# A change to a kernel

A Trainium2 kernel in raw Bass. Each change is traced through the code before it is run; then its result is given, and at the end why.

## The inputs

From the reference program:

~~~python
kernel_name = 'mk_conv_preact_d4_conv_nchw384_r4_a704d7'
~~~

The reference program's inputs, by name, type and shape:

~~~text
x: float32 [16, 96, 16, 16]
L0_conv_qkv_w: float32 [288, 96]
L0_conv_qkv_b: float32 [288]
L0_conv_proj_w: float32 [96, 96]
L0_conv_proj_b: float32 [96]
L0_conv_rpb_table: float32 [225, 12]
L0_conv_rel_index: int32 [64, 64]
L1_conv_w_qkv: float32 [96, 1152]
L1_conv_w_out: float32 [384, 96]
L1_conv_b_out: float32 [96]
L1_conv_pos_emb: float32 [15, 15]
L2_conv_w_dw: float32 [96, 1, 3, 3]
L2_conv_w_pw: float32 [96, 96, 1, 1]
L3_conv_q_w: float32 [96, 96]
L3_conv_q_gamma: float32 [96]
L3_conv_q_beta: float32 [96]
L3_conv_q_mean: float32 [96]
L3_conv_q_var: float32 [96]
L3_conv_k_w: float32 [96, 96]
L3_conv_k_gamma: float32 [96]
L3_conv_k_beta: float32 [96]
L3_conv_k_mean: float32 [96]
L3_conv_k_var: float32 [96]
L3_conv_v_w: float32 [96, 96]
L3_conv_v_gamma: float32 [96]
L3_conv_v_beta: float32 [96]
L3_conv_v_mean: float32 [96]
L3_conv_v_var: float32 [96]
L3_conv_p_w: float32 [96, 96]
L3_conv_p_gamma: float32 [96]
L3_conv_p_beta: float32 [96]
L3_conv_p_mean: float32 [96]
L3_conv_p_var: float32 [96]
~~~

## The kernel

This version passes the check below. Parts that the changes do not touch are left out, as marked.

~~~python
from contextlib import ExitStack
import numpy as np
import concourse.bass as bass
from concourse import mybir
F32 = mybir.dt.float32
BF16 = mybir.dt.bfloat16
I32 = mybir.dt.int32
ALU = mybir.AluOpType
ACT = mybir.ActivationFunctionType
AX = mybir.AxisListType
B, C, SIDE = 16, 96, 16
T = SIDE * SIDE
WIN, WT, NW = 8, 64, 4
HEADS, NP, NU, NH = 12, 3, 2, 2
# ... lines 15 to 24 left out
PAIR_COLS = 2 * WT
CONSTS = {}
_at = 0
for _name, _n in (("ident", 128), ("qmask0", NP), ("kmask0", NH), ("kmask1", NH), ("group_mean", C), ("ones", 128),
                  ("head_blocks", C), ("masks", 2 * WT), ("rows", 2), ("minus_half", 1), ("perm", NW * WT)):
# ... lines 30 to 32 left out
def constants():
    c = np.zeros((128, N_CONST), np.float32)
    p = np.arange(128)
    def put(name, value, rows=128):
        a, b = CONSTS[name]
        c[:rows, a:b] = value
    put("ident", np.eye(128))
    put("qmask0", (p[:, None] % 64 // (NH * HD0) == np.arange(NP)) * np.float32(HD0 ** -0.5))
# ... lines 41 to 43 left out
    put("group_mean", (ch[:, None] // GROUP == ch[None] // GROUP) / np.float32(GROUP * T), C)
# ... lines 45 to 51 left out
        m[w % 2, :, w // 2] = (ud & (w % 2 == 1)) | (lr & (w // 2 == 1))
    put("masks", m.reshape(128, 2 * WT) * np.float32(NEG))
    perm = np.zeros((WT, NW, WT))
    for w in range(NW):
        src = tok // WIN * WIN + (tok % WIN + w // 2 * 4) % WIN
        perm[WT - 1 - src, w, tok] = 1
    put("perm", perm.reshape(WT, NW * WT), WT)
    put("minus_half", -0.5)
    put("rows", np.stack([p, p + REL_LO], 1))
    return c
class Attention:
    def __init__(self, n, hd):
        self.n, self.hd = n, hd
# ... lines 65 to 74 stand in the diff
        return [i for i, use in enumerate(self.plan) if use[0] == "v"][j if self.wide else 0]
    def rank(self, i):
        return sum((use[0] == "v") == (self.plan[i][0] == "v") for use in self.plan[:i])
class AttentionSems:
    def __init__(self, sem, n):
        self.xn_ready = sem(f"l{n}_xn_ready")
        self.qk_ready = sem(f"l{n}_qk_ready")
        self.v_ready = sem(f"l{n}_v_ready")
        self.evac_a = sem(f"l{n}_evac_a")
        self.evac_b = sem(f"l{n}_evac_b")
        self.scores_ready = sem(f"l{n}_scores_ready")
        self.scores_free = sem(f"l{n}_scores_free")
        self.biased = sem(f"l{n}_biased")
# ... lines 88 to 91 left out
        self.probsT_sb = sem(f"l{n}_probsT_sb")
        self.pv_done = sem(f"l{n}_pv_done")
        self.divided = sem(f"l{n}_divided")
        self.turned = sem(f"l{n}_turned")
        self.heads_sb = sem(f"l{n}_heads_sb")
        self.out_ready = sem(f"l{n}_out_ready")
        self.y_ready = sem(f"l{n}_y_ready")
        self.residual = sem(f"l{n}_residual")
def build(nc, a, out):
    ctx = ExitStack()
    with ctx:
        ctx.enter_context(nc.allow_non_contiguous_dma(reason="small weights and tables, loaded once"))
        def sb(name, shape, dt=F32):
            return ctx.enter_context(nc.sbuf_tensor(name, shape, dt))
        def sem(name):
            return ctx.enter_context(nc.semaphore(name))
# ... lines 108 to 115 stand in the diff
        x = sb("x", [C, B * T])
        cst = sb("cst", [128, N_CONST])
        def const(name, rows=128):
            lo, hi = CONSTS[name]
            return cst[0:rows, lo:hi]
        ident = const("ident")
        ones = const("ones")
        w0_raw = sb("w0_raw", [C, 3, C])
        w0T = sb("w0T", [128, 2 * 128 + C])
        b0_qk = sb("b0_qk", [128, 2])
        b0_q = sb("b0_q", [128, NP])
        b0_k = sb("b0_k", [128, NH])
# ... lines 128 to 139 left out
        p1 = sb("p1", [128, NP, C])
# ... lines 141 to 173 left out
        xn = [sb(f"xn{i}", [128, T]) for i in range(2)]
        q0 = [sb(f"q0_{i}", [128, NP, T]) for i in range(2)]
        k0 = [sb(f"k0_{i}", [128, NW, NH, WT]) for i in range(2)]
        v0 = [sb(f"v0_{i}", [128, NW, NP * NU, NH * (HD0 + 1)]) for i in range(2)]
        q1 = [sb(f"q1_{i}", [128, NP, T]) for i in range(2)]
        k1 = [sb(f"k1_{i}", [128, NP, NW, NH, WT]) for i in range(2)]
        v1 = [sb(f"v1_{i}", [128, NW, NP * NU, NH * (HD1 + 1)]) for i in range(2)]
        probs = [sb(f"probs{i}", [128, NU, NP * NH, WT]) for i in range(2)]
        row_max = [sb(f"row_max{i}", [128, NU, NP * NH]) for i in range(2)]
        probsT = [sb(f"probsT{i}", [128, NP * 128]) for i in range(4)]
        inv_sum = [sb(f"inv_sum{i}", [128, 2 * HEADS]) for i in range(2)]
        headsN = [sb(f"headsN{i}", [128, INNER]) for i in range(2)]
        heads0 = [sb(f"heads0_{i}", [128, T]) for i in range(2)]
        heads1 = [sb(f"heads1_{i}", [128, NP, T]) for i in range(2)]
        act_first_exp = sb("act_first_exp", [128, 1])
        y_attn = sb("y_attn", [C, T])
        pad = [sb(f"pad{i}", [C, SIDE + 2, 2, SIDE + 2]) for i in range(2)]
        conv = [sb(f"conv{i}", [C, 2 * SIDE, SIDE]) for i in range(2)]
        xn3 = sb("xn3", [C, 2 * T])
        spike_in = sb("spike_in", [128, 2 * T], BF16)
        relu3 = [sb(f"relu3_{i}", [C, 3, 2 * T]) for i in range(2)]
        qkv3 = [sb(f"qkv3_{i}", [C, 3, 2 * T], BF16) for i in range(2)]
        relu_a = sb("relu_a", [C, 2 * T])
        rounded_a = sb("rounded_a", [C, 2 * T])
        rounded = sb("rounded", [C, 2 * T])
# ... lines 199 to 202 left out
        spike_a = sb("spike_a", [128, 2 * T], BF16)
        y3 = sb("y3", [C, 2 * T])
        y_out = [sb(f"y_out{i}", [C, 2 * T]) for i in range(2)]
# ... lines 206 to 217 left out
        gn_step = sem("gn_step")
# ... lines 219 to 221 left out
        L0, L1 = Attention(0, HD0), Attention(1, HD1)
        L0.s, L1.s = AttentionSems(sem, 0), AttentionSems(sem, 1)
        N_X = 4
        def wait(eng, s, v):
            if not (isinstance(v, int) and v <= 0):
                return eng.wait_ge(s, v)
        def x_of(s, n=1):
            return x[:, bass.ds(s * T, n * T)]
# ... lines 230 to 233 left out
        def x_in_of(L, s):
            return (x_turned if L.wide else x)[:, bass.ds(s * T, T)]
# ... lines 236 to 239 left out
        def shifted_pieces(image_like, turned):
            half = WIN // 2
            rolled = turned.rearrange("c (b y x) -> c b y x", b=2, x=WIN)
            pieces = []
            for rows, rows_rolled in ((slice(half, SIDE), slice(0, SIDE - half)), (slice(0, half), slice(SIDE - half, SIDE))):
                lines = image_like.rearrange("c (y x) -> c y x", x=SIDE)[:, rows]
# ... lines 246 to 251 left out
        def _(sp):
# ... lines 253 to 255 left out
            for i in range(N_X):
                sp.dma_start(x[:, i * n * T:(i + 1) * n * T].rearrange("c (b t) -> c b t", t=T),
# ... lines 258 to 267 left out
        def first_loads():
            yield w0_raw[:, :, :], a["L0_conv_qkv_w"].rearrange("(t o) i -> o t i", o=C)
            bias_qk = a["L0_conv_qkv_b"].rearrange("(t p u e) -> u p e t", t=3, p=NP, u=NU)[:, :, :, 0:2]
            for u in range(NU):
                for p in range(NP + 1):
                    at_ = u * 64 + p * NH * HD0
                    yield b0_qk[at_:at_ + NH * HD0, :], bias_qk[u, p % NP]
# ... lines 275 to 277 left out
        def late_loads():
            yield w1[0:C, :], a["L1_conv_w_qkv"]
            yield p1[:, :, :], a["L1_conv_w_out"].rearrange("(p r) c -> r p c", p=NP)
# ... lines 281 to 299 left out
        zero_buffers = [w0T[:, :], p0T[C:, :], *(t[C:, :] for t in xn), *(t[C:, :] for t in heads0),
# ... lines 301 to 317 left out
        def dve_prepare(dve):
# ... lines 319 to 331 left out
            lo = CONSTS["rows"][0]
# ... lines 333 to 340 left out
            step(nc.vector.tensor_tensor(bias1[:, :, :], ps_mix[:, 0:2 * WT].rearrange("p (j k) -> p j k", j=2),
# ... lines 342 to 344 left out
            for u in range(NU):
                step(nc.vector.tensor_copy(
                    w0T[0:C, 0:256].rearrange("c (t u r) -> c u t r", t=2, u=NU)[:, u, :, 0:48].rearrange("c t (p e) -> c t p e", p=NP),
                    bank[0][0:C, 0:2 * C].rearrange("c (t p u e) -> c u t p e", t=2, p=NP, u=NU)[:, u]))
            step(nc.vector.tensor_copy(w0T[0:C, 256:], bank[0][0:C, 2 * C:3 * C]))
            dve.wait_ge(pe_prep, PE_P0)
            step(nc.vector.tensor_copy(p0T[0:C, :], bank[1][0:C, 0:C]))
# ... lines 352 to 355 left out
            def bias_banks(first, end):
                for i in range(first, end):
# ... lines 358 to 360 left out
                    src = bank[2 + i][0:WT, 0:n * 3 * HEADS].rearrange("q (k part g) -> q g k part", k=n, part=3)
# ... lines 362 to 382 left out
            w3 = bank[1][0:C, C:5 * C]
# ... lines 384 to 389 left out
            step(nc.vector.tensor_scalar(q_mean[:, 2:3], bank[0][0:C, 0:1], 1.0 / (C * C), 1e-5, ALU.mult, ALU.max))
# ... lines 391 to 401 left out
            step(nc.vector.tensor_copy(pwT[:, :], bank[0][0:C, C:2 * C]))
# ... lines 403 to 406 left out
        def pe_prepare(pe):
            pe.wait_ge(table_in, TABLE_IN)
            pe.wait_ge(pos_in, 16 * WIN)
            for w in range(NW):
                for yb in range(2):
                    for xb in range(2):
# ... lines 413 to 415 left out
                        last = nc.tensor.matmul(block44(ps_mix[c * WT:(c + 1) * WT, j * WT:(j + 1) * WT], yb, xb),
                                                const("perm", WT)[:, w * WT:(w + 1) * WT],
                                                block44(pos[:, :], yb, xb ^ (w // 2)), start=True, stop=True)
            last.then_inc(pe_prep, 1)
            pe.wait_ge(w_in, W_IN)
            for t in range(3):
                last = nc.tensor.transpose(bank[0][0:C, t * C:(t + 1) * C], w0_raw[:, t, :], ident[0:C, 0:C])
            last.then_inc(pe_prep, 1)
            nc.tensor.transpose(bank[1][0:C, 0:C], p0_raw[:, :], ident[0:C, 0:C]).then_inc(pe_prep, 1)
            pe.wait_ge(dve_prep, done["onehot"])
            for i, k0_ in enumerate(range(0, WT, BIAS_KEYS)):
# ... lines 427 to 429 left out
                for k in range(k0_, min(k0_ + BIAS_KEYS, WT)):
                    for t, n in ((0, REL_LO), (1, REL - REL_LO)):
                        sel = onehot[0:n, t, :].rearrange("r (q k) -> r q k", k=WT)[:, :, k]
                        last = nc.tensor.matmul(bank[2 + i][0:WT, (k - k0_) * 3 * HEADS:(k - k0_ + 1) * 3 * HEADS],
                                                sel, table_parts[0:n, t, :, :], start=(t == 0), stop=(t == 1))
                last.then_inc(pe_prep, 1)
            pe.wait_ge(dve_prep, done["pw_u"])
            nc.tensor.transpose(bank[0][0:C, C:2 * C], pw_u[:, :], ident[0:C, 0:C]).then_inc(pe_prep, 1)
        def pe_late_weights(pe):
            pe.wait_ge(dve_prep, done["pw_abs"])
            for j in range(4):
                last = nc.tensor.transpose(bank[1][0:C, (1 + j) * C:(2 + j) * C], w3_raw[:, j, :], ident[0:C, 0:C])
            last.then_inc(pe_prep, 1)
            nc.tensor.matmul(bank[0][0:C, 0:1], ones[0:C, 0:C], pw_abs[:, :], start=True, stop=True).then_inc(pe_prep, 1)
        STEPS = 8
        SPAN = T // 2
        HB = B // 2
        def gn_count(layer, half):
            return layer * 2 + half + 1
        def dve_stats(dve, layer, s, n=1):
            for j in range(n):
                nc.vector.bn_stats(stats[:, bass.ds((s + j) * 6, 6)], (x_turned if layer == 1 else x)[:, bass.ds((s + j) * T, T)]).then_inc(stat, 1)
        def dve_group_norm(dve, layer, half):
            n = [(gn_count(layer, half) - 1) * STEPS]
            def step(ins):
                n[0] += 1
                ins.then_inc(gn_step, 1)
                dve.wait_ge(gn_step, n[0])
            dve.wait_ge(stat, layer * B + (half + 1) * HB)
# ... lines 459 to 467 left out
            dve.wait_ge(gn_pe, gn_count(layer, half))
            step(nc.vector.tensor_scalar(gn_mean[:, of], ps_mix[0:C, 0:HB], float(SPAN), None, ALU.mult))
            step(nc.vector.tensor_scalar(gn_negmean[:, of], gn_mean[:, of], -1.0, None, ALU.mult))
            step(nc.vector.tensor_tensor(gn_m2[:, :], gn_mean[:, of], gn_mean[:, of], ALU.mult))
            step(nc.vector.tensor_tensor(gn_var[:, :], ps_mix[0:C, HB:2 * HB], gn_m2[:, :], ALU.subtract))
        def pool_group_norm(pool, layer, half):
            n = gn_count(layer, half)
            of = slice(half * HB, (half + 1) * HB)
            pool.wait_ge(gn_step, n * STEPS)
# ... lines 477 to 482 left out
        def gn_ready(eng, layer, half):
            eng.wait_ge(gn_done, 2 * gn_count(layer, half))
        def pe_group_norm(pe, layer, half):
            pe.wait_ge(gn_step, (gn_count(layer, half) - 1) * STEPS + 4)
            nc.tensor.matmul(ps_mix[0:C, 0:2 * HB], const("group_mean", C), gn_in[:, :], start=True, stop=True).then_inc(gn_pe, 1)
        def bank_of(L, parity, i):
            b = (i + parity * len(L.plan)) % 2
            before = sum(L.plan[j][2] for j in range(i) if (j + parity * len(L.plan)) % 2 == b)
            return b, before
        def evacs(L, parity):
            tot = [0, 0]
            for i, use in enumerate(L.plan):
                tot[(i + parity * len(L.plan)) % 2] += use[2]
            return tot
        def evac_before(L, s, parity, b):
            both = evacs(L, 0)[b] + evacs(L, 1)[b]
            if isinstance(s, int):
                return s // 2 * both + (evacs(L, 0)[b] if s % 2 else 0)
            return s.pair * both + (evacs(L, 0)[b] if parity else 0)
        class Sample:
            def __init__(self, pair, parity):
                self.pair, self.parity = pair, parity
            def __add__(self, n):
                return self.pair * 2 + (self.parity + n)
            __radd__ = __add__
            def __mul__(self, n):
                return self.pair * (2 * n) + self.parity * n
            __rmul__ = __mul__
            def shift(self, n):
                return Sample(self.pair + (self.parity + n) // 2, (self.parity + n) % 2)
        def moved(s, n):
            return s + n if isinstance(s, int) else s.shift(n)
        def parity(s):
            return s % 2 if isinstance(s, int) else s.parity
        def win_count(s, w):
            return s * NW + (w + 1)
# ... lines 519 to 522 left out
        def evacuated(eng, L, s, i):
            par = parity(s)
            b, before = bank_of(L, par, i)
            eng.wait_ge(evac_sem(L, par, i), evac_before(L, s, par, b) + before + L.plan[i][2])
        def pe_qkv(pe, L, s, i0, i1):
            par = parity(s)
            if i0 == 0:
                pe.wait_ge(L.s.xn_ready, s + 1)
            for i in range(i0, i1):
                kind, j, _ = L.plan[i]
                b, before = bank_of(L, par, i)
                wait(pe, evac_sem(L, par, i), evac_before(L, s, par, b) + before)
                o = ps_qkv[b]
                if kind != "v":
                    w = w1 if L.wide else w0T
                    for half in {"q": (0,), "k": (1,), "qk": (0, 1)}[kind]:
                        col = half * (INNER if L.wide else 128) + j * 128
                        last = nc.tensor.matmul(o[:, half * T:(half + 1) * T], w[:, col:col + 128], xn[par][:, :],
                                                start=True, stop=True)
                    last.then_inc(L.s.qk_ready, 1)
                    continue
                n = NP * NU * L.hd
                w_v = (w1[:, 2 * INNER:3 * INNER] if L.wide else w0T[:, 256:]).rearrange("i (g h d) -> i h g d", h=NH, d=L.hd)
                windows = range(2 * j, 2 * j + 2) if L.wide else range(NW)
                for at_, w in enumerate(windows):
                    for h in range(NH):
                        last = nc.tensor.matmul(o[h * WT:(h + 1) * WT, at_ * n:(at_ + 1) * n], xn[par][:, w * WT:(w + 1) * WT],
                                                w_v[:, h], start=True, stop=True)
                last.then_inc(L.s.v_ready, 1)
        def pe_scores(pe, L, s, j):
# ... lines 553 to 555 left out
            free = wait(pe, L.s.biased, pair_count(s, j - 1))
            if free is not None:
                free.then_inc(L.s.scores_free, 1)
            par = parity(s)
            for p in range(NP):
                for c in range(2):
                    w = 2 * j + c
                    for u in range(NU):
                        rows = slice(u * 64, (u + 1) * 64)
                        q = (q1 if L.wide else q0)[par][rows, p, w * WT:(w + 1) * WT]
                        k = k1[par][rows, p, w, :, :] if L.wide else k0[par][rows, w, :, :]
                        one = nc.tensor.matmul(ps_scores[c * WT:(c + 1) * WT, u, p * 128:(p + 1) * 128], q, k,
                                               start=True, stop=True)
                        if p == NP - 1 and c == 1:
# ... lines 570 to 578 stand in the diff
            par, n = parity(s), NH * (L.hd + 1)
            if L.wide:
                evacuated(pe, L, s, L.v_index(j))
                wait(pe, L.s.divided, pair_count(s, j - 1))
            elif j == 0:
                evacuated(pe, L, s, L.v_index(0))
                wait(pe, L.s.divided, s * 1)
            for g in range(NP * NU):
                p, u = g // NU, g % NU
                for c in range(2):
                    at_ = (0 if L.wide else j * NP * NU * n) + g * n
                    v = (v1 if L.wide else v0)[par][:, 2 * j + c, g, :]
                    last = nc.tensor.matmul(ps_heads[c * WT:(c + 1) * WT, at_:at_ + n],
                                            probsT[2 * j + u][:, p * 128 + c * WT:p * 128 + (c + 1) * WT], v,
                                            start=True, stop=True)
            last.then_inc(L.s.pv_done, 1)
        def head_count(L, s, j):
            return pair_count(s, j) if L.wide else s + 1
        def heads_before(L, s, j, n):
# ... lines 598 to 616 stand in the diff
                    last = nc.tensor.matmul(o, p1[:, p, :], heads1[parity(s)][:, p, :], start=(p == 0), stop=(p == NP - 1))
            else:
                last = nc.tensor.matmul(o, p0T[:, :], image_of_windows(heads0[parity(s)][:, :]), start=True, stop=True)
            last.then_inc(L.s.out_ready, 1)
        def act_norm(act, L, s):
            act.wait_ge(gn_done, 2 * gn_count(L.n, 0))
            if isinstance(s, int) and s < 2 and L.n:
                act.wait_ge(L0.s.v_ready, (B - 1 + s) * L0.v_uses)
            wait(act, L.s.v_ready, s * L.v_uses - L.v_uses)
            src = x_in_of(L, s) if L.wide else windows_of_image(x_in_of(L, s))
            dst = xn[parity(s)][0:C, :]
            nc.scalar.activation(dst if L.wide else dst.rearrange("c (b y x) -> c b y x", b=2, x=WIN), src, ACT.Identity,
                                 bias=gn_shift[:, bass.ds(s * 1, 1)],
                                 scale=gn_rstd[:, bass.ds(s * 1, 1)]).then_inc(L.s.xn_ready, 1)
# ... lines 631 to 644 stand in the diff
            wait(act, L.s.residual, s * 4)
            nc.scalar.activation(y_attn[:, :], ps_mix[0:C, 0:T], ACT.Identity,
                                 bias=(p1_b if L.wide else p0_b)[:, 0:1]).then_inc(L.s.y_ready, 1)
        def evac_q(eng, L, s, i, j, slot):
            par = parity(s)
            b, _ = bank_of(L, par, i)
            if L.wide:
                src, dst = ps_qkv[b][:, 0:T], q1[par][:, j, :]
                if eng == "act":
                    return nc.scalar.activation(dst, src, ACT.Copy, scale=HD1 ** -0.5)
                return nc.vector.tensor_scalar(dst, src, HD1 ** -0.5, None, ALU.mult)
            src, dst = ps_qkv[b][:, 0:T], q0[par][:, slot, :]
            lo = CONSTS["qmask0"][0] + slot
            scale, bias = cst[:, lo:lo + 1], b0_q[:, slot:slot + 1]
            if eng == "act":
                return nc.scalar.activation(dst, src, ACT.Identity, scale=scale, bias=bias)
            return nc.vector.tensor_scalar(dst, src, scale, bias, ALU.mult, ALU.add)
        def evac_k(eng, L, s, i, j, h):
            par = parity(s)
            b, _ = bank_of(L, par, i)
            src = by_window(ps_qkv[b][:, T:2 * T])
# ... lines 666 to 673 left out
            if eng == "act":
                return nc.scalar.activation(dst, src, ACT.Identity, scale=scale, bias=bias)
            return nc.vector.tensor_scalar(dst, src, scale, bias, ALU.mult, ALU.add)
        def evac_v(eng, L, s, i, j, h):
            par = parity(s)
            b, _ = bank_of(L, par, i)
            rows, n = slice(h * WT, (h + 1) * WT), (2 if L.wide else NW) * NP * NU
            src = ps_qkv[b][rows, 0:n * L.hd].rearrange("k (g d) -> k g d", d=L.hd)
            dst = (v1 if L.wide else v0)[par][rows, 2 * j:2 * j + (2 if L.wide else NW), :, h * (L.hd + 1):h * (L.hd + 1) + L.hd]
            dst = dst.rearrange("k w g d -> k (w g) d")
            return nc.scalar.copy(dst, src) if eng == "act" else nc.vector.tensor_copy(dst, src)
        def evacuate(eng, who, L, s, i, first=0, end=99):
            kind, j, _ = L.plan[i]
            if kind == "v":
                todo = [lambda h=h: evac_v(who, L, s, i, j, h) for h in range(NH)]
            else:
                todo = []
                if kind != "k":
                    todo += [lambda h=h: evac_q(who, L, s, i, j, h) for h in range(L.slots)]
                if kind != "q":
                    todo += [lambda h=h: evac_k(who, L, s, i, j, h) for h in range(NH)]
            if first == 0 and kind == "v":
                eng.wait_ge(L.s.v_ready, s * L.v_uses + (L.rank(i) + 1))
                wait(eng, L.s.pv_done, pair_count(s, -3))
            elif first == 0:
                eng.wait_ge(L.s.qk_ready, s * L.qk_uses + (L.rank(i) + 1))
# ... lines 700 to 706 stand in the diff
                dve.wait_ge(L0.s.transposed, win_count(B - 1, 2 * j + 1))
            scores = ps_scores[:, :, 0:NP * NH * WT]
            if L.wide:
                scores = scores.rearrange("r u (g k) -> r u g k", k=WT)
                out = probs[j][:, :, :, :]
                b = bias1[:, j, :].unsqueeze(1).unsqueeze(1).broadcast_to([128, NU, NP * NH, WT])
            else:
                out = probs[j][:, :, :, :].rearrange("r u (p h) k -> r u p (h k)", p=NP)
# ... lines 715 to 720 stand in the diff
        def dve_heads(dve, L, s, j):
            dve.wait_ge(L.s.pv_done, pair_count(s, j))
            wait(dve, L.s.turned, heads_before(L, s, j, 2))
            groups = HEADS if L.wide else 2 * HEADS
            src = ps_heads[:, 0:groups * (L.hd + 1)].rearrange("q (g d) -> q g d", g=groups)
            dst = head_buffer(L, s, j)[:, 0:groups * L.hd].rearrange("q (g d) -> q g d", g=groups)
            inv = inv_sum[j if L.wide else parity(s)][:, 0:groups]
            nc.vector.reciprocal(inv, src[:, :, L.hd]).then_inc(L.s.inverted, 1)
            dve.wait_ge(L.s.inverted, head_count(L, s, j))
            nc.vector.tensor_tensor(dst, src[:, :, 0:L.hd], inv.unsqueeze(2).broadcast_to([128, groups, L.hd]),
                                    ALU.mult).then_inc(L.s.divided, 1)
        def dve_new_x(dve, L, s):
            dve.wait_ge(L.s.residual, s * 4 + 4)
            dve_stats(dve, L.n + 1, s)
        def by_row(r):
            return r.unsqueeze(2).broadcast_to([128, NP * NH, WT])
        def pool_shift(pool, L, s, w):
            if w % 2 == 0:
                pool.wait_ge(L.s.maxed, pair_count(s, w // 2))
            unit = probs[w // 2][:, w % 2, :, :]
            nc.gpsimd.tensor_tensor(unit, unit, by_row(row_max[w // 2][:, w % 2, :]),
                                    ALU.subtract).then_inc(L.s.shifted, 1)
        def pool_residual(pool, L, s):
            pool.wait_ge(L.s.y_ready, s + 1)
            pool.wait_ge(gn_done, 2 * gn_count(L.n, 0))
            y = shifted_pieces(x_of(s), y_attn[:, :]) if L.wide else shifted_pieces(y_attn[:, :], x_in_of(L1, s))
            for (straight, turned), (old, new) in zip(y, shifted_pieces(x_of(s), x_in_of(L1, s))):
                if L.wide:
                    nc.gpsimd.tensor_tensor(old, turned, new, ALU.add).then_inc(L.s.residual, 1)
                else:
                    nc.gpsimd.tensor_tensor(new, straight, old, ALU.add).then_inc(L.s.residual, 1)
        def pair_at(s, j):
            return moved(s, j // 2), j % 2
        def pe_sample(pe, L, s, prev, nxt, nxt2):
            pe_scores(pe, L, s, 1)
            if prev:
# ... lines 757 to 770 stand in the diff
            if nxt and L.wide:
                pe_qkv(pe, L, moved(s, 1), L.v_index(1), L.v_index(1) + 1)
            pe_transpose(pe, L, s, 2)
# ... lines 774 to 819 stand in the diff
            for w in (2, 3):
                pool_shift(pool, L, s, w)
            if prev == 2:
                pool_residual(pool, L, moved(s, -2))
            if nxt:
                for w in (0, 1):
                    pool_shift(pool, L, moved(s, 1), w)
        def attention_loop(eng, L, body, half_norm):
            body(eng, L, 0, 0, True, True)
            if half_norm:
                half_norm(eng, L.n, 1)
            body(eng, L, 1, 1, True, True)
            if eng is nc.scalar:
                gn_ready(eng, L.n, 1)
            with eng.Fori(0, B // 2 - 2) as i:
                for par in range(2):
                    body(eng, L, Sample(i + 1, par), 2, True, True)
            if half_norm:
                half_norm(eng, L.n + 1, 0)
            body(eng, L, B - 2, 2, True, False)
# ... lines 840 to 860 stand in the diff
            if before:
                pe_values(pe, before, B - 1, 1)
            last_qk = L.qk_indices()[-1] + 1
            pe_qkv(pe, L, 0, 0, last_qk)
            if before:
# ... lines 866 to 872 stand in the diff
                evacuate(act, "act", L, 0, i)
# ... lines 874 to 880 stand in the diff
                dve_heads(dve, before, B - 1, 1)
            evacuate(dve, "dve", L, 0, L.v_index(0))
            dve_scores(dve, L, 0, 0)
            if L.wide:
                evacuate(dve, "dve", L, 0, L.v_index(1))
            if before:
                dve_new_x(dve, before, B - 2)
                dve_new_x(dve, before, B - 1)
        def pool_first(pool, L, before):
            if before:
                pool_residual(pool, before, B - 2)
            for w in (0, 1):
# ... lines 893 to 896 left out
        N2 = 2 * T
# ... lines 898 to 915 left out
        def act_pad(act, j, par):
            for k in range(2):
                s = j * 2 + k
                act.wait_ge(gn_done, 2 * gn_count(2, 0))
                nc.scalar.activation(pad[par][:, 1:SIDE + 1, k, 1:SIDE + 1], image(x_of(s)), ACT.Identity,
                                     bias=gn_shift[:, bass.ds(s, 1)], scale=gn_rstd[:, bass.ds(s, 1)]).then_inc(l2_norm, 1)
        def tap_of(par, t):
            rows = pad[par][:, :, :, :].rearrange("c y b x -> c (y b) x")
            return rows[:, t // 3 * 2:t // 3 * 2 + 2 * SIDE, t % 3:t % 3 + SIDE]
        DVE_TAPS = 9 - PE_TAPS
        def dve_depthwise(dve, j, par):
            dve.wait_ge(l2_norm, j * 2 + 2)
            wait(dve, l2_pw, j - 1)
# ... lines 929 to 936 left out
        def pe_pointwise(pe, j, par):
            pe.wait_ge(l2_norm, j * 2 + 2)
            wait(pe, l2_y, j - 1)
            o = bank[par][0:C, :].rearrange("c (y x) -> c y x", x=SIDE)
# ... lines 941 to 943 left out
            nc.tensor.matmul(bank[par][0:C, :], pwT[:, :], conv[par][:, :, :].rearrange("c y x -> c (y x)"),
                             start=False, stop=True).then_inc(l2_pw, 1)
        def act_l2_out(act, j, par):
            act.wait_ge(l2_pw, j + 1)
            wait(act, l2_res, j - 1)
            nc.scalar.copy(y_out[par][:, :].rearrange("c (b y x) -> c y b x", b=2, x=SIDE),
                           bank[par][0:C, :].rearrange("c (y b x) -> c y b x", b=2, x=SIDE)).then_inc(l2_y, 1)
        def pool_l2_residual(pool, j, par):
            pool.wait_ge(l2_y, j + 1)
            pool.wait_ge(gn_done, 2 * gn_count(2, 0))
# ... lines 954 to 957 left out
        def act_l2(act, j, par, nxt, nxt2):
            act_l2_out(act, j, par)
            if nxt2:
                act_pad(act, j + 2, par)
        def dve_l2(dve, j, par, nxt, nxt2):
            if nxt:
                dve_depthwise(dve, j + 1, 1 - par)
            if not (isinstance(j, int) and j == 0):
                dve_l2_stats(dve, j - 1)
            if not nxt:
                dve_l2_stats(dve, j)
        def pool_l2(pool, j, par, nxt, nxt2):
            pool_l2_residual(pool, j, par)
        def pe_l2(pe, j, par, nxt, nxt2):
            if nxt:
                pe_pointwise(pe, j + 1, 1 - par)
        l3 = {n: sem("l3_" + n) for n in ("norm", "spike_a0", "spike", "qkv", "relu", "round_a", "round",
                                          "turned", "turned_sb", "kv", "kv_step", "attn", "relu_a", "round_b",
# ... lines 976 to 978 left out
        def act_l3_norm(act, j, par):
            wait(act, l3["spike_a0"], j * 1)
            for k in range(2):
                s = j * 2 + k
                act.wait_ge(gn_done, 2 * gn_count(3, 0))
                nc.scalar.activation(xn3[:, k * T:(k + 1) * T], x_of(s), ACT.Relu, bias=gn_shift[:, bass.ds(s, 1)],
                                     scale=gn_rstd[:, bass.ds(s, 1)]).then_inc(l3["norm"], 1)
        def dve_l3_spike(dve, j, par):
# ... lines 987 to 989 left out
            wait(dve, l3["qkv"], j * 3)
            nc.vector.tensor_scalar(spike_in[0:C, :], rounded[:, :], ROUND, None, ALU.subtract).then_inc(l3["spike"], 1)
        def pe_l3_qkv(pe, j, par):
            pe.wait_ge(l3["spike"], j + 1)
            wait(pe, l3["relu"], j * 3)
            if isinstance(j, int) and j == 0:
                pe.wait_ge(l2_y, PAIRS)
            for i in range(3):
                for part in range(3):
                    last = nc.tensor.matmul(bank[i][0:C, :], w3_parts[:, part, i * C:(i + 1) * C], spike_in[:, :],
                                            start=(part == 0), stop=(part == 2))
                last.then_inc(l3["qkv"], 1)
        def act_l3_relu(act, j, par):
            for i in range(3):
                act.wait_ge(l3["qkv"], j * 3 + (i + 1))
                if i == 0:
                    wait(act, l3["round"], j * 3 - 3)
                nc.scalar.activation(relu3[par][:, i, :], bank[i][0:C, :], ACT.Relu, bias=bn_b[:, i:i + 1],
                                     scale=bn_s4[:, i:i + 1]).then_inc(l3["relu"], 1)
        def dve_l3_round(dve, j, par):
            for i in range(3):
# ... lines 1011 to 1013 left out
                if i == 0:
                    wait(dve, l3["attn"], j - 1)
                nc.vector.tensor_scalar(qkv3[par][:, i, :], relu3[par][:, i, :], ROUND, None, ALU.subtract).then_inc(l3["round"], 1)
        turned = bank[3][:, :].bitcast(BF16)[:, 0:8 * C].rearrange("t (k b c) -> t k b c", k=2, c=C)
        def pe_l3_turn(pe, j, par):
            pe.wait_ge(l3["round"], j * 3 + 3)
            wait(pe, l3["turned_sb"], j)
            for k in range(2):
                for b in range(4):
                    last = nc.tensor.transpose(turned[:, k, b, :], qkv3[par][:, 1 + k, b * 128:(b + 1) * 128], ident_b[:, :])
            last.then_inc(l3["turned"], 1)
        def act_l3_turn(act, j, par):
            act.wait_ge(l3["turned"], j + 1)
            wait(act, l3["kv"], j)
            nc.scalar.copy(kvT[:, :, :, :], turned).then_inc(l3["turned_sb"], 1)
        def pe_l3_kv(pe, j, par):
            pe.wait_ge(l3["turned_sb"], j + 1)
            wait(pe, l3["kv_step"], j * 4)
            for b in range(4):
                last = nc.tensor.matmul(bank[4][0:C, b // 2 * C:(b // 2 + 1) * C], kvT[:, 0, b, :], kvT[:, 1, b, :],
                                        start=(b % 2 == 0), stop=(b % 2 == 1))
            last.then_inc(l3["kv"], 1)
        def dve_l3_kv(dve, j, par):
# ... lines 1037 to 1042 left out
            step(nc.vector.tensor_tensor(kv[:, :, :], bank[4][0:C, 0:2 * C].rearrange("d (b e) -> d b e", b=2),
                                         const("head_blocks", C).unsqueeze(1).broadcast_to([C, 2, C]), ALU.mult))
            wait(dve, l3["attn"], j)
# ... lines 1046 to 1048 left out
        def pe_l3_attn(pe, j, par):
            pe.wait_ge(l3["kv_step"], j * 4 + 4)
            wait(pe, l3["relu_a"], j)
            for b in range(2):
                for part in range(2):
                    last = nc.tensor.matmul(bank[5][0:C, b * T:(b + 1) * T], kv_parts[:, part, b, :],
                                            qkv3[par][:, 0, b * T:(b + 1) * T], start=(part == 0), stop=(part == 1))
            last.then_inc(l3["attn"], 1)
        def act_l3_attn(act, j, par):
            act.wait_ge(l3["attn"], j + 1)
            wait(act, l3["round_b"], j)
            nc.scalar.activation(relu_a[:, :], bank[5][0:C, :], ACT.Relu, scale=ATTN_SCALE).then_inc(l3["relu_a"], 1)
        def dve_l3_attn(dve, j, par):
            dve.wait_ge(l3["relu_a"], j + 1)
            wait(dve, l3["spike_a"], j)
            nc.vector.tensor_scalar(rounded_a[:, :], relu_a[:, :], 4.0, ROUND, ALU.min, ALU.add).then_inc(l3["round_b"], 1)
            dve.wait_ge(l3["round_b"], j + 1)
            wait(dve, l3["proj"], j)
            nc.vector.tensor_scalar(spike_a[0:C, :], rounded_a[:, :], ROUND, None, ALU.subtract).then_inc(l3["spike_a"], 1)
        def pe_l3_proj(pe, j, par):
            pe.wait_ge(l3["spike_a"], j + 1)
            wait(pe, l3["y"], j)
            for part in range(3):
                last = nc.tensor.matmul(bank[6][0:C, :], w3_parts[:, part, 3 * C:4 * C], spike_a[:, :],
                                        start=(part == 0), stop=(part == 2))
            last.then_inc(l3["proj"], 1)
        def act_l3_proj(act, j, par):
            act.wait_ge(l3["proj"], j + 1)
            wait(act, l3["out"], j)
            nc.scalar.activation(y3[:, :], bank[6][0:C, :], ACT.Identity, bias=bn_b[:, 3:4],
                                 scale=bn_s4[:, 3:4]).then_inc(l3["y"], 1)
        def pool_l3_out(pool, j, par):
            pool.wait_ge(l3["y"], j + 1)
            wait(pool, stored[par], j * 8 - par * 8)
            pool.wait_ge(gn_done, 2 * gn_count(3, 0))
            nc.gpsimd.tensor_tensor(y_out[par][:, :], y3[:, :], x_pair(j), ALU.add).then_inc(l3["out"], 1)
        def sp_l3(sp, j, par, nxt, nxt2):
# ... lines 1086 to 1088 left out
        def pe_l3(pe, j, par, nxt, nxt2):
            pe_l3_attn(pe, j, par)
            if nxt:
                pe_l3_turn(pe, j + 1, 1 - par)
                pe_l3_kv(pe, j + 1, 1 - par)
            if nxt2:
                pe_l3_qkv(pe, j + 2, par)
            pe_l3_proj(pe, j, par)
        def act_l3(act, j, par, nxt, nxt2):
            if nxt2:
                act_l3_norm(act, j + 2, par)
            act_l3_attn(act, j, par)
            if nxt:
                act_l3_turn(act, j + 1, 1 - par)
            if nxt2:
                act_l3_relu(act, j + 2, par)
            act_l3_proj(act, j, par)
        def dve_l3(dve, j, par, nxt, nxt2):
            if nxt2:
                dve_l3_spike(dve, j + 2, par)
            dve_l3_attn(dve, j, par)
            if nxt:
                dve_l3_kv(dve, j + 1, 1 - par)
            if nxt2:
                dve_l3_round(dve, j + 2, par)
        def pool_l3(pool, j, par, nxt, nxt2):
            pool_l3_out(pool, j, par)
        @block.vector
        def _(dve):
# ... lines 1118 to 1124 left out
            dve_first(dve, L0, None)
            attention_loop(dve, L0, dve_sample, dve_group_norm)
            dve_first(dve, L1, L0)
            attention_loop(dve, L1, dve_sample, dve_group_norm)
            dve_heads(dve, L1, B - 1, 1)
            dve_depthwise(dve, 0, 0)
            dve_new_x(dve, L1, B - 2)
            dve_new_x(dve, L1, B - 1)
# ... lines 1133 to 1140 left out
        def _(pe):
# ... lines 1142 to 1149 left out
            pe_first(pe, L0, None)
            attention_loop(pe, L0, pe_sample, pe_attention_norm)
            pe_first(pe, L1, L0)
            attention_loop(pe, L1, pe_sample, pe_attention_norm)
            pe_values(pe, L1, B - 1, 1)
            pe_last(pe, L1)
# ... lines 1156 to 1163 left out
        def _(act):
            act.wait_ge(table_in, TABLE_IN)
            nc.scalar.activation(act_first_exp[:, :], cst[:, 0:1], ACT.Exp).then_inc(first_exp, 1)
            act.wait_ge(dve_prep, done["all"])
            act.wait_ge(late_in, LATE_IN)
            act_first(act, L0, None)
            attention_loop(act, L0, act_sample, None)
            act_first(act, L1, L0)
            attention_loop(act, L1, act_sample, None)
            act_last(act, L1)
# ... lines 1174 to 1189 left out
        def _(pool):
# ... lines 1191 to 1200 left out
            pool_first(pool, L0, None)
            attention_loop(pool, L0, pool_sample, pool_group_norm)
            pool_first(pool, L1, L0)
            attention_loop(pool, L1, pool_sample, pool_group_norm)
            for s in (B - 2, B - 1):
                pool_residual(pool, L1, s)
# ... lines 1207 to 1227 left out
~~~

## The check

Each version is built for the chip and then run in the instruction-level simulator with its race detector on. The run must end, and the outputs must be finite and agree with the reference within bounds. A version can fail by a data race, a semaphore race, a deadlock, NaN or inf, wrong values, a read of memory that it has not written, or a refusal by the build. The simulator fills memory that was never written with NaN and refuses most reads of bytes that still belong to an earlier tile.

## Change 1, to the kernel above

~~~diff
--- before.py
+++ after.py
@@ -65,10 +65,9 @@
         self.wide = hd == HD1
         self.slots = 1 if self.wide else NP
         self.plan = [("qk", 0, 3), ("qk", 1, 3), ("v", 0, 2), ("qk", 2, 3), ("v", 1, 2)] if self.wide else \
-            [("q", 0, 3), ("v", 0, 2), ("k", 0, 2)]
+            [("q", 0, 3), ("k", 0, 2), ("v", 0, 2)]
         self.qk_uses = 3 if self.wide else 2
         self.v_uses = 2 if self.wide else 1
-        self.ahead2 = 2 if self.wide else 1
     def qk_indices(self):
         return [i for i, use in enumerate(self.plan) if use[0] != "v"]
     def v_index(self, j):
@@ -108,8 +107,7 @@
         ps_scores = ctx.enter_context(nc.psum_tensor("ps_scores", [128, 2, 512], F32))
         bank = [ps_scores[:, i, :] for i in range(2)]
         bank += [ctx.enter_context(nc.psum_tensor(f"bank{i}", [128, 512], F32)) for i in range(2, 8)]
-        ps_probsT = bank[2]
-        ps_headsT = bank[3]
+        ps_probsT = bank[2:4]
         ps_heads = bank[4]
         ps_qkv = bank[5:7]
         ps_mix = bank[7]
@@ -570,9 +568,9 @@
                             one.then_inc(L.s.scores_ready, 1)
         def pe_transpose(pe, L, s, w):
             pe.wait_ge(L.s.shifted, win_count(s, w))
-            wait(pe, L.s.probsT_sb, win_count(s, w - 1))
+            wait(pe, L.s.probsT_sb, win_count(s, w - 2))
             for p in range(NP):
-                last = nc.tensor.transpose(ps_probsT[:, p * 128:(p + 1) * 128], probs[w // 2][:, w % 2, 2 * p:2 * p + 2, :], ident)
+                last = nc.tensor.transpose(ps_probsT[w % 2][:, p * 128:(p + 1) * 128], probs[w // 2][:, w % 2, 2 * p:2 * p + 2, :], ident)
             last.then_inc(L.s.transposed, 1)
         def pe_values(pe, L, s, j):
             pe.wait_ge(L.s.probsT_sb, win_count(s, 2 * j + 1))
@@ -598,19 +596,24 @@
             return pair_count(s, j - n) if L.wide else s + (1 - n)
         def head_buffer(L, s, j):
             return headsN[j if L.wide else parity(s)]
+        def pe_mix_normed(pe, L, s, first_late):
+            pe.wait_ge(gn_step, (gn_count(L.n, 1) + (isinstance(s, int) and s >= first_late)) * STEPS)
         def pe_turn(pe, L, s, j):
             pe.wait_ge(L.s.divided, head_count(L, s, j))
             wait(pe, L.s.heads_sb, heads_before(L, s, j, 1))
+            if j == 1:
+                wait(pe, L.s.y_ready, s * 1)
+            pe_mix_normed(pe, L, s, B - 3)
             rows = 128 if L.wide else C
             for p in range(NP if L.wide else 2):
-                last = nc.tensor.transpose(ps_headsT[0:rows, p * 128:(p + 1) * 128],
+                last = nc.tensor.transpose(ps_mix[0:rows, p * 128:(p + 1) * 128],
                                            head_buffer(L, s, j)[:, p * rows:(p + 1) * rows], ident)
             last.then_inc(L.s.turned, 1)
         def pe_out(pe, L, s):
-            pe.wait_ge(L.s.heads_sb, head_count(L, s, 1))
+            turned = moved(s, 1) if L.wide and not (isinstance(s, int) and s == B - 1) else s
+            pe.wait_ge(L.s.heads_sb, head_count(L, turned, 1 if turned is s else 0))
             wait(pe, L.s.y_ready, s * 1)
-            half_norms = gn_count(L.n, 1) + (isinstance(s, int) and s >= B - 4)
-            pe.wait_ge(gn_step, half_norms * STEPS)
+            pe_mix_normed(pe, L, s, B - 4)
             o = ps_mix[0:C, 0:T]
             if L.wide:
                 for p in range(NP):
@@ -631,14 +634,14 @@
         def act_exp(act, L, s, w):
             act.wait_ge(L.s.transposed, win_count(s, w))
             wait(act, L.s.pv_done, pair_count(s, w // 2 - 2))
-            nc.scalar.activation(probsT[w][:, :], ps_probsT[:, 0:NP * 128], ACT.Exp).then_inc(L.s.probsT_sb, 1)
+            nc.scalar.activation(probsT[w][:, :], ps_probsT[w % 2][:, 0:NP * 128], ACT.Exp).then_inc(L.s.probsT_sb, 1)
         def act_heads(act, L, s, j):
             act.wait_ge(L.s.turned, head_count(L, s, j))
             if L.wide:
                 nc.scalar.copy(heads1[parity(s)][:, :, j * PAIR_COLS:(j + 1) * PAIR_COLS],
-                               ps_headsT[:, 0:NP * PAIR_COLS].rearrange("r (p q) -> r p q", p=NP)).then_inc(L.s.heads_sb, 1)
+                               ps_mix[:, 0:NP * PAIR_COLS].rearrange("r (p q) -> r p q", p=NP)).then_inc(L.s.heads_sb, 1)
             else:
-                nc.scalar.activation(heads0[parity(s)][0:C, :], ps_headsT[0:C, 0:T], ACT.Identity,
+                nc.scalar.activation(heads0[parity(s)][0:C, :], ps_mix[0:C, 0:T], ACT.Identity,
                                      bias=b0_v[:, 0:1]).then_inc(L.s.heads_sb, 1)
         def act_out(act, L, s):
             act.wait_ge(L.s.out_ready, s + 1)
@@ -700,7 +703,7 @@
                 wait(eng, L.s.scores_ready, s * NW - NW)
             for one in todo[first:end]:
                 one().then_inc(evac_sem(L, parity(s), i), 1)
-        def dve_scores(dve, L, s, j):
+        def dve_scores(dve, L, s, j, between=None):
             dve.wait_ge(L.s.scores_ready, win_count(s, 2 * j + 1))
             wait(dve, L.s.transposed, win_count(s, 2 * j - 3))
             if isinstance(s, int) and s == 0 and L.n:
@@ -715,6 +718,8 @@
                 scores = scores.rearrange("r u (p k) -> r u p k", p=NP)
                 b = bias0[:, :, :].rearrange("r (p u h) k -> r u p (h k)", p=NP, u=NU)
             nc.vector.tensor_tensor(out, scores, b, ALU.add).then_inc(L.s.biased, 1)
+            if between:
+                evacuate(dve, "dve", L, *between)
             dve.wait_ge(L.s.biased, pair_count(s, j))
             nc.vector.tensor_reduce(row_max[j][:, :, :].rearrange("r u g -> r (u g)"),
                                     probs[j][:, :, :, :].rearrange("r u g k -> r (u g) k"), AX.X, ALU.max).then_inc(L.s.maxed, 1)
@@ -757,14 +762,14 @@
                 pe_values(pe, L, moved(s, -1), 1)
             if nxt:
                 pe_qkv(pe, L, moved(s, 1), L.v_index(0), L.v_index(0) + 1)
+            if prev and L.wide:
+                pe_turn(pe, L, moved(s, -1), 0)
             pe_transpose(pe, L, s, 0)
-            if nxt:
-                pe_qkv(pe, L, moved(s, 1), L.v_index(0) + 1, L.v_index(0) + 2)
+            if nxt and L.wide:
+                pe_qkv(pe, L, moved(s, 1), L.v_index(0) + 1, L.v_index(1))
+            pe_transpose(pe, L, s, 1)
             if prev == 2:
                 pe_out(pe, L, moved(s, -2))
-            pe_transpose(pe, L, s, 1)
-            if prev and L.wide:
-                pe_turn(pe, L, moved(s, -1), 0)
             if nxt:
                 pe_scores(pe, L, moved(s, 1), 0)
             pe_values(pe, L, s, 0)
@@ -774,46 +779,37 @@
             if nxt2:
                 pe_qkv(pe, L, moved(s, 2), 0, 1)
             pe_transpose(pe, L, s, 3)
-            if nxt2 and L.wide:
-                pe_qkv(pe, L, moved(s, 2), 1, 2)
             if prev:
                 pe_turn(pe, L, moved(s, -1), 1)
+            if nxt2:
+                pe_qkv(pe, L, moved(s, 2), 1, 2)
         def act_sample(act, L, s, prev, nxt, nxt2):
-            late = L.v_index(0) + 1
+            if prev and L.wide:
+                act_heads(act, L, moved(s, -1), 0)
             act_exp(act, L, s, 0)
-            if nxt:
-                evacuate(act, "act", L, moved(s, 1), late, 0, 1)
+            if nxt and L.wide:
+                evacuate(act, "act", L, moved(s, 1), L.v_index(0) + 1)
             act_exp(act, L, s, 1)
-            if nxt:
-                evacuate(act, "act", L, moved(s, 1), late, 1)
+            if nxt2:
+                act_norm(act, L, moved(s, 2))
             if prev == 2:
                 act_out(act, L, moved(s, -2))
-            if nxt2:
-                act_norm(act, L, moved(s, 2))
-            if prev and L.wide:
-                act_heads(act, L, moved(s, -1), 0)
             act_exp(act, L, s, 2)
             if nxt2:
-                evacuate(act, "act", L, moved(s, 2), 0, 0, 1)
+                evacuate(act, "act", L, moved(s, 2), 0)
             act_exp(act, L, s, 3)
-            if nxt2:
-                evacuate(act, "act", L, moved(s, 2), 0, 1)
-                if L.wide:
-                    evacuate(act, "act", L, moved(s, 2), 1)
             if prev:
                 act_heads(act, L, moved(s, -1), 1)
+            if nxt2:
+                evacuate(act, "act", L, moved(s, 2), 1)
         def dve_sample(dve, L, s, prev, nxt, nxt2):
-            dve_scores(dve, L, s, 1)
+            dve_scores(dve, L, s, 1, (moved(s, 1), L.v_index(0)) if nxt else None)
             if prev:
                 dve_heads(dve, L, moved(s, -1), 1)
             if nxt:
-                evacuate(dve, "dve", L, moved(s, 1), L.v_index(0))
-            if nxt:
-                dve_scores(dve, L, moved(s, 1), 0)
+                dve_scores(dve, L, moved(s, 1), 0, (moved(s, 1), L.v_index(1)) if L.wide else None)
             if L.wide:
                 dve_heads(dve, L, s, 0)
-                if nxt:
-                    evacuate(dve, "dve", L, moved(s, 1), L.v_index(1))
             if prev == 2:
                 dve_new_x(dve, L, moved(s, -2))
         def pool_sample(pool, L, s, prev, nxt, nxt2):
@@ -840,21 +836,21 @@
             body(eng, L, B - 1, 2, False, False)
         def pe_attention_norm(pe, layer, half):
             if half == 0:
-                pe.wait_ge((L0, L1)[layer - 1].s.y_ready, B - 4)
+                pe.wait_ge((L0, L1)[layer - 1].s.heads_sb, head_count((L0, L1)[layer - 1], B - 4, 1))
             else:
                 if layer:
                     pe.wait_ge(L0.s.y_ready, B)
             pe_group_norm(pe, layer, half)
         def pe_last(pe, L):
-            pe_out(pe, L, B - 2)
             if L.wide:
                 pe_turn(pe, L, B - 1, 0)
+            pe_out(pe, L, B - 2)
             pe_turn(pe, L, B - 1, 1)
             pe_out(pe, L, B - 1)
         def act_last(act, L):
-            act_out(act, L, B - 2)
             if L.wide:
                 act_heads(act, L, B - 1, 0)
+            act_out(act, L, B - 2)
             act_heads(act, L, B - 1, 1)
             act_out(act, L, B - 1)
         def pe_first(pe, L, before):
@@ -866,7 +862,7 @@
                 pe_last(pe, before)
             pe_scores(pe, L, 0, 0)
             pe_qkv(pe, L, 0, last_qk, len(L.plan))
-            pe_qkv(pe, L, 1, 0, L.ahead2)
+            pe_qkv(pe, L, 1, 0, 2)
         def act_first(act, L, before):
             act_norm(act, L, 0)
             for i in L.qk_indices():
@@ -874,7 +870,7 @@
             if before:
                 act_last(act, before)
             act_norm(act, L, 1)
-            for i in range(L.ahead2):
+            for i in range(2):
                 evacuate(act, "act", L, 1, i)
         def dve_first(dve, L, before):
             if before:
~~~

### Trace

1. Hunks in order.
   - L0 plan becomes q, k, v; `ahead2` goes.
   - `ps_probsT = bank[2:4]`; `ps_headsT` is removed.
   - `pe_transpose` writes `ps_probsT[w % 2]` and waits `probsT_sb` at `w - 2`.
   - `pe_turn` writes `ps_mix` (bank 7), with `y_ready` for j=1 and a `gn_step` wait; `pe_out` has a new `heads_sb` target.
   - `act_exp` and `act_heads` read the new banks.
   - `dve_scores` gains `between`.
   - The four engines' sample bodies, `pe_attention_norm`, `pe_last`, `act_last`, `pe_first` and `act_first` are reordered.

2. Transposes. Window number is 4s+w, and the bank is 2 + w%2. `win_count(s, w-2)` is 4s+w-1, so windows through w-2 have been read by ACT. At s=0, w=0,1 the targets are -1 and 0 and the waits are skipped. At s=5, w=0 the target is 19, so window 18, the bank's last occupant, is gone. At the first L1 transpose the L1 counter gives nothing, but `pe_values(pe, before, B - 1, 1)` waited L0 `probsT_sb` at 64, all windows. Closed for both banks.

3. Does bank 7 hold two live results in L0? PE order in body s is out(s-2), then turn(s-1,1). out(s-2) follows turn(s-2,1) and waits `heads_sb` at s-1, which is that turn's read. turn(s-1,1) waits `y_ready` at s-1, which is out(s-2)'s read. At body 2: `heads_sb`≥1, then `y_ready`≥1. In `pe_last`, out(14) waits 15, turn(15) waits `y_ready` 15, out(15) waits `heads_sb` 16. Every write follows the previous read.

4. The same in L1. Order is turn(s-1,0), out(s-2), turn(s-1,1). The first waits `heads_sb` ≥ 2(s-1), the read of turn(s-2,1). out(s-2) takes `turned` = s-1, pair 0, so `heads_sb` ≥ 2s-1: the read just made. turn(s-1,1) waits `y_ready` ≥ s-1. For s=14 passed to `pe_out`, `turned` is 15, target 31, and `pe_last` puts turn(15,0) before it; for 15 `turned is s` and the target is 32. In the loop `moved` returns a fresh Sample, so `turned is s` is False as needed.

5. Group norm also writes `ps_mix`. The Fori covers s=2..13, so norm (n+1, 0) follows body 13, whose last bank 7 user is turn(12,1). The new wait is `head_count(..., B - 4, 1)`: 13 for L0, 26 for L1, exactly that read; out(11) was read before turn(12,1) could start. After it, body 14 issues turn(13) and out(12). `first_late` is B-3=13 for turns and B-4=12 for outs, so both wait the extra 8 steps. Norm (n, 1) sits after body 0, where no turn or out is issued; body 1's turn(0) waits `gn_count(n,1)*8`. Norm (1,1) waits L0 `y_ready` 16. Samples in the loop are not ints and get the base count. No hole.

6. Could those `gn_step` waits hang? The DVE reaches the norm after the same body as PE. Body 13 on DVE needs no PE, ACT or Pool work later than body 13; `heads_sb` for turn(12,1) comes from ACT body 13. PE then waits step +4 and supplies `gn_pe`. The order is acyclic.

7. L0 bank alternation with length 3. Parity 0: q b0, k b1, v b0; parity 1: q b1, k b0, v b1. Uses alternate across samples, so k(s+1) reuses v(s)'s bank and v(s+1) reuses q(s+1)'s. Totals: b0 has 5 then 2, b1 has 2 then 5; `evac_before` computes these from the plan. ACT and DVE both increment one semaphore, but PE writes each use only after the prior total, so increments cannot mix.

8. Reused `xn`. `act_norm(s+2)` waits `v_ready` ≥ (s+1)·v_uses, meaning v(s) finished. With v now last in L0, q and k of s precede it on PE, and the Trainium skill says matmuls complete in program order. At L1 s=0 the target is 15, sample 14 done; at s=1 it is 16.

9. Layer crossing in the qkv banks. L1 index 0 writes b0, last held by k(15); index 1 writes b1, last held by v(15). `evacuated(pe, L, s, L.v_index(0))` in values(15,0) closes v(15). For k(15) the lines opening `pe_scores` are left out; scores(15) read the evacuated k, which needs such a wait in any plan.

10. Does `between` deadlock the DVE? In scores(s,1) the DVE waits `v_ready` for s+1, before max. PE has scores(s,1), values(s-1,1), then that qkv. values(s-1,1) needs exp(s-1,3) from ACT body s-1 and, in L1, divided(s-1,0) from DVE body s-1. Neither needs max(s,1). In scores(s+1,0) of L1 the DVE waits v1(s+1): PE first does values(s,0), which needs divided(s-1,1), earlier in DVE body s, and exp(s,1), whose max(s,0) came in body s-1. The reduce still has `dve.wait_ge(L.s.biased, ...)`. The v buffer is protected by `pv_done` ≥ 2s for sample s+1, values(s-1,1).

11. ACT against PE, L1 body s: heads(s-1,0) / turn; exp0; evac index 3 / qkv 3 after transpose 0; exp1; norm(s+2); out(s-2) / PE out after transpose 1; exp2; evac(s+2,0) / qkv before transpose 3; exp3; heads(s-1,1); evac(s+2,1). Both lists agree. qkv(s+2,1) needs v1(s+1) or v(s+1) evacuated, done by DVE in body s. act_out(s-2) needs residual(s-3), Pool body s-1. Prologue: L1 qkv(1,1) waits index 4 of sample 0, evacuated in `dve_first`.

12. Head buffers. `heads1[par]` written by act_heads(s-1,0) was last read by out(s-3), issued in PE body s-1 before the turn it waits on. `heads0` is held the same way, by the `turned` wait. `turned` targets for `headsN` are met: turn(s-1,0) precedes dve_heads(s,0)'s need.

13. Legality and later banks. Turn writes 384 fp32 columns, 1536 bytes, within one bank; ACT reads exactly those. L0 writes 96 rows by 256 columns (2·128 stride, 128 tokens each), all read. Layer 3's bank 3 follows all of L1 through its residuals.

14. Riskiest is bank 7 shared by turn, out and norm; the `heads_sb`, `y_ready` and `gn_step` waits of steps 3 to 5 cover every adjacent pair. The forecast is a pass, with residual doubt in the unprinted opening of `pe_scores`.

Verdict before the run: it passes the check (chance of passing: 87 in 100).

### Result

The version passed the check. It also gave the right result on a Trainium2 chip.

## Why change 1 passed

A near version failed with a data race:

~~~text
PsumBankConflict: PSUM bank conflict (core 0): Activation READ(bank7) and the earlier PE WRITE(bank7) both use PSUM bank 7, partitions 0-31, and nothing orders them: the earlier instruction is PE instruction #2649 and engine Activation is only synchronized with PE instructions through #2646.
Prior Instruction I-2985 :  PE Matmult out=[dt.float32@bank7_set+256:[[512, 128], [1, 128]]] in=[dt.float32@cst_set:[[842, 128], [1, 128]], dt.float32@headsN0_set+256:[[384, 128], [1, 128]]] start_tensor_calc=True stop_tensor_calc=True is_transpose=True tile_size=(128, 128) tile_position=(0, 0)  update:S[l1_turned]++1
[cut]
~~~

From that version to this one:

~~~diff
--- before.py
+++ after.py
@@ -611,5 +611,5 @@
             last.then_inc(L.s.turned, 1)
         def pe_out(pe, L, s):
-            turned = moved(s, 1) if L.wide and not (isinstance(s, int) and s >= B - 2) else s
+            turned = moved(s, 1) if L.wide and not (isinstance(s, int) and s == B - 1) else s
             pe.wait_ge(L.s.heads_sb, head_count(L, turned, 1 if turned is s else 0))
             wait(pe, L.s.y_ready, s * 1)
@@ -843,13 +843,13 @@
             pe_group_norm(pe, layer, half)
         def pe_last(pe, L):
-            pe_out(pe, L, B - 2)
             if L.wide:
                 pe_turn(pe, L, B - 1, 0)
+            pe_out(pe, L, B - 2)
             pe_turn(pe, L, B - 1, 1)
             pe_out(pe, L, B - 1)
         def act_last(act, L):
-            act_out(act, L, B - 2)
             if L.wide:
                 act_heads(act, L, B - 1, 0)
+            act_out(act, L, B - 2)
             act_heads(act, L, B - 1, 1)
             act_out(act, L, B - 1)
~~~

The likeliest place to break was bank 7, which after the change holds head transposes as well as the projection. In `pe_turn` only j == 1 waits for the projection's read: `if j == 1: wait(pe, L.s.y_ready, s * 1)`. A pair-0 turn in L1 has no such wait; of ACT's reads of bank 7 it waits only for those that `heads_sb` counts. It is safe because `pe_sample` and `pe_last` issue turn(·,0), then `pe_out`, then turn(·,1).

The near version's `pe_last` issued `pe_out(14)` first and `pe_turn(15, 0)` next. That turn needed `heads_sb` ≥ 30, already met, and nothing made it wait for `act_out(14)` to read bank 7. The message fits: the PE write is a transpose of `headsN0` at column 256, the third of the three that end in `l1_turned`, #2649. ACT is synchronized through #2646, just before the three. The ACT read is likely `act_out(14)`, since its own instruction is cut.

Here `pe_out(14)` follows turn(15,0) and waits for `heads_sb` ≥ 31, that turn's read. The next turn, (15,1), waits for `y_ready` ≥ 15. `act_last` has the same order.

The rule is on the Trainium skill's PSUM page: two engines on one bank and quadrant at once collide, so accesses are guarded by bank and quadrant. The message reports the unordered pair.

The trace in hindsight. The forecast was right. Step 4 decided it: for s=14 it gives "target 31, and `pe_last` puts turn(15,0) before it". It did not say that a j=0 turn has no `y_ready` wait.

One step is false. Step 1 lists `pe_attention_norm`, `pe_first` and `act_first` among bodies that "are reordered". The first changes only its wait, from `y_ready` to `heads_sb`. The other two only replace `L.ahead2` by 2, so L0 now issues and evacuates two uses of sample 1 instead of one. It also says "The four engines' sample bodies", but only those of PE, ACT and DVE change; `pool_sample` stands in the diff only as unchanged context.

Step 9 rested on the left-out opening of `pe_scores`. The `evac_sem` and `pair_count` definitions behind steps 4, 7 and 10 are left out too. The pass settles for the simulator the doubts in steps 9 and 14; the chip result was also right.

To carry over. When two kinds of result come to share one PSUM bank, list each write to it in issue order, prologue and tail included, and find the wait that covers the previous occupant's read. A wait placed on only one branch, such as j == 1, protects only the order in which that branch comes next.
